# A change to a kernel

A Trainium2 kernel in raw Bass. Each change is traced through the code before it is run; then its result is given, and at the end why.

## The inputs

From the reference program:

~~~python
kernel_name = 'mk_macaron_d2_jaxref_r4_a6fd8c'
~~~

The reference program's inputs, by name, type and shape:

~~~text
L0_attn_hidden_states: float32 [2, 2048, 256]
L0_attn_in_proj_w: float32 [1024, 256]
L0_attn_conv_w: float32 [512, 1, 4]
L0_attn_conv_b: float32 [512]
L0_attn_x_proj_w: float32 [96, 512]
L0_attn_dt_proj_w: float32 [512, 64]
L0_attn_dt_proj_b: float32 [512]
L0_attn_dt_ln_w: float32 [64]
L0_attn_b_ln_w: float32 [16]
L0_attn_c_ln_w: float32 [16]
L0_attn_A_log: float32 [512, 16]
L0_attn_D: float32 [512]
L0_attn_out_proj_w: float32 [256, 512]
L0_ffn_W_exp: float32 [256, 1024]
L0_ffn_b_exp: float32 [1024]
L0_ffn_up_weights: float32 [10, 512, 2, 2]
L0_ffn_up_bias: float32 [1024]
L0_ffn_down_weights: float32 [10, 512, 2, 2]
L0_ffn_W_con: float32 [1024, 256]
L0_ffn_b_con: float32 [256]
L0_ffn_down_bias: float32 [256]
L1_attn_w_qkv: float32 [768, 256]
L1_attn_w_out: float32 [256, 256]
L1_ffn_gate_w: float32 [8, 256]
L1_ffn_fc1_w: float32 [8, 1024, 256]
L1_ffn_fc1_b: float32 [8, 1, 1024]
L1_ffn_fc2_w: float32 [8, 1024, 256]
L1_ffn_fc2_b: float32 [8, 1, 256]
~~~

## The kernel

This version passes the check below. Parts that the changes do not touch are left out, as marked.

~~~python
from contextlib import ExitStack
import concourse.bass as bass
from concourse import mybir
F32 = mybir.dt.float32
BF16 = mybir.dt.bfloat16
F32R = mybir.dt.float32r
I32 = mybir.dt.int32
ALU = mybir.AluOpType
ACT = mybir.ActivationFunctionType
AX = mybir.AxisListType
P = 128
BATCH, SEQ, D = 2, 2048, 256
TOK = BATCH * SEQ
KD = D // P
BLK = 512
NBLK = TOK // BLK
TPB = BLK // P
# ... lines 18 to 20 left out
FH = 1024
FM = FH // P
STAGES = 10
INNER, STATE, TAPS, RANK = 512, 16, 4, 64
IB = INNER // P
XD = RANK + 2 * STATE
HPAD = SEQ + TAPS - 1
HEADS, HD = 16, 16
HPB = P // HD
SPARSE = 64
NSTR = SEQ // SPARSE
QT = SEQ // P
# ... lines 33 to 37 left out
class Room:
    def __init__(self, nc, ctx, tag):
        self.nc, self.ctx, self.tag = nc, ctx, tag
    def sb(self, name, shape, dt=F32):
        return self.ctx.enter_context(self.nc.sbuf_tensor(f"{self.tag}_{name}", shape, dt))
    def ps(self, name, shape, dt=F32):
        return self.ctx.enter_context(self.nc.psum_tensor(f"{self.tag}_{name}", shape, dt))
    def sem(self, name):
        sem = self.nc.alloc_semaphore(f"{self.tag}_{name}")
        Room.sems.append(sem)
        return sem
# ... lines 49 to 59 left out
def low_part(engine, low, x, high):
    return engine.tensor_tensor(low, x, high.bitcast(F32), ALU.subtract)
# ... lines 62 to 105 left out
        xT = [r.sb(f"xT_{part}", [P, KD, n * P], F32R) for part in ("high", "low")]
# ... lines 107 to 111 left out
def fold_block(nc, g, a):
    with ExitStack() as ctx:
# ... lines 114 to 122 left out
        ps = [r.ps(f"ps{i}", [P, BLK]) for i in range(4)]
# ... lines 124 to 126 left out
        w_in = [[r.sem(f"w_{n}_in{b}") for b in range(2)] for n in ("up", "down")]
        dv = r.sem("dv")
        rows = r.sem("rows")
        turned = r.sem("turned")
# ... lines 131 to 174 left out
            nc.vector.tensor_copy(g["w_up"][:], mats[0][0][:]).then_inc(dv, 1)
# ... lines 176 to 201 left out
        def _(pe):
# ... lines 203 to 209 left out
            for m in range(FM):
# ... lines 211 to 215 left out
                if m % 2:
                    t.then_inc(turned, 1)
        @block.scalar
        def _(act):
            for m2 in range(FM // 2):
                act.wait_ge(turned, m2 + 1)
# ... lines 222 to 227 left out
def ffn_block(nc, tag, g, x_in, x_out):
    with ExitStack() as ctx:
# ... lines 230 to 234 left out
        hid_high, hid_low = (r.sb(f"hid_{part}", [P, FM, BLK], F32R) for part in ("high", "low"))
        y = r.sb("y", [P, TPB, D])
        up_w = [r.sb(f"up_{part}", [P, KD, FH], F32R) for part in ("high", "low")]
        down_w = [r.sb(f"down_{part}", [P, FM, D], F32R) for part in ("high", "low")]
        w_high, w_low = r.sem("w_high"), r.sem("w_low")
        h_ps = [r.ps(f"h_ps{i}", [P, BLK]) for i in range(3)]
        y_ps = [r.ps(f"y_ps{i}", [P, BLK])[:, 0:D] for i in range(3)]
        xb_ready, h_ps_ready, hid_ready, low_ready, y_ps_ready, y_ready, stored = (
            r.sem(n) for n in ("xb_ready", "h_ps_ready", "hid_ready", "low_ready", "y_ps_ready", "y_ready", "stored"))
        block = ctx.enter_context(nc.Block())
        LAST = NBLK - 1
        @block.sync
        def _(sp):
            def load(i):
                sp.dma_start(x[:], tiles(x_in, i)).then_inc(s["x_loaded"], 16)
            def store(i):
                sp.wait_ge(y_ready, TPB * (i + 1))
                sp.dma_start(tiles(x_out, i), y[:]).then_inc(stored, 16)
# ... lines 253 to 259 left out
            sp.wait_ge(stored, 16 * NBLK)
        @block.gpsimd
        def _(pool):
            def biased(i):
                pool.wait_ge(s["x_loaded"], 16 * (i + 1))
                pool.wait_ge(y_ready, TPB * i)
                nc.gpsimd.tensor_tensor(xb[:], x[:], g["half_bias"][:].unsqueeze(1).to_broadcast([P, TPB, D]),
                                        ALU.add).then_inc(xb_ready, 1)
# ... lines 268 to 271 left out
        def _(dve):
            def take_y(i):
                dve.wait_ge(xb_ready, i + 1)
                dve.wait_ge(stored, 16 * i)
                for j in range(TPB):
                    dve.wait_ge(y_ps_ready, TPB * i + j + 1)
                    nc.vector.scalar_tensor_tensor(out=y[:, j, :], in0=y_ps[j % 3], scalar=0.5,
                                                   in1=xb[:, j, :], op0=ALU.mult, op1=ALU.add)\
                        .then_inc(y_ready, 1)
            def hid_lows(i):
# ... lines 282 to 292 stand in the diff
                ln_low(nc, dve, i + 1, xT, xT_ps, s)
                take_y(i)
            hid_lows(LAST)
            take_y(LAST)
        @block.scalar
        def _(act):
            def take_xT(i):
                ln_high(nc, act, i, xT, xT_ps, s, h_ps_ready, FM * i)
            def gelu(i):
                act.wait_ge(low_ready, FM * i)
                act.wait_ge(y_ps_ready, TPB * i)
                for m in range(FM):
                    act.wait_ge(h_ps_ready, FM * i + m + 1)
                    for h in (hid_high, hid):
                        nc.scalar.activation(h[:, m, :], h_ps[m % 3][:], ACT.Gelu, bias=g["b_up"][:, m:m + 1],
                                             scale=1.0).then_inc(hid_ready, 1)
            for name, w in (("w_up", up_w), ("w_down", down_w)):
                nc.scalar.copy(w[0][:], g[name][:]).then_inc(w_high, 1)
# ... lines 311 to 316 left out
        def _(pe):
# ... lines 318 to 335 left out
            pe.wait_ge(w_low, 2)
# ... lines 337 to 342 left out
def inproj_block(nc, g, a, x_in, proj_T):
    with ExitStack() as ctx:
# ... lines 345 to 349 left out
        ws = [r.sb(f"w_{part}", [P, KD, 2 * INNER], F32R) for part in ("high", "low")]
        o = [r.sb(f"o{i}", [P, IB, BLK]) for i in range(2)]
        p_ps = [r.ps(f"p_ps{i}", [P, BLK]) for i in range(4)]
        w_in, w_high, w_low, p_ps_ready, o_ready, padded = (
            r.sem(n) for n in ("w_in", "w_high", "w_low", "p_ps_ready", "o_ready", "padded"))
        stored = [r.sem(f"stored{h}") for h in range(2)]
        block = ctx.enter_context(nc.Block())
        LAST = NBLK - 1
# ... lines 358 to 360 left out
        def _(sp):
            out3 = proj_T.rearrange("(k p) t -> p k t", p=P)
            def load(i):
                sp.dma_start(x[:], tiles(x_in, i)).then_inc(s["x_loaded"], 16)
# ... lines 365 to 399 left out
        def _(act):
# ... lines 401 to 413 left out
            nc.scalar.copy(ws[0][:], w[:]).then_inc(w_high, 1)
# ... lines 415 to 420 left out
        def _(pe):
            def project(i):
                pe.wait_ge(s["xT_ready"], KD * (i + 1))
                for m in range(NM):
                    pe.wait_ge(o_ready, NM * i + max(m - 3, 0))
# ... lines 426 to 429 left out
            pe.wait_ge(w_low, 1)
# ... lines 431 to 435 left out
def mamba_block(nc, g, a, x_in, proj_T, bc_T, x_out):
    with ExitStack() as ctx:
# ... lines 438 to 461 left out
        xdT = r.sb("xdT", [XD, BLK])
# ... lines 463 to 476 left out
        s = {n: r.sem(n) for n in names}
        gate_in = [r.sem(f"gate_in{b}") for b in range(2)]
        B_in = [r.sem(f"B_in{b}") for b in range(2)]
        C_in = [r.sem(f"C_in{b}") for b in range(2)]
        block = ctx.enter_context(nc.Block())
        LAST = NBLK - 1
        NORM = 9
        SOFT = 2 * IB + 2
# ... lines 485 to 492 stand in the diff
                eng.wait_ge(s[name], value)
        def all_steps(eng, step, end):
            step(0, 0, True, False)
            with eng.Fori(0, (NBLK - 2) // 2) as i:
                step(i * 2 + 1, 1, False, False)
# ... lines 498 to 502 left out
        def _(sp):
# ... lines 504 to 517 left out
            def store_bc(n):
                sp.wait_ge(s["xdT_ready"], n + 1)
                sp.dma_start(bc_T[:, bass.ds(n * BLK + BLK, BLK)], xdT[RANK:XD, :]).then_inc(s["bc_stored"], 16)
            def store_out(c):
                sp.wait_ge(s["o_ready"], TPB * (c + 1))
                sp.dma_start(tiles(x_out, c), xr[:]).then_inc(s["stored"], 16)
            def step(c):
# ... lines 525 to 536 left out
                if c:
                    store_out(c - 1)
                    sp.wait_ge(s["stored"], 16 * c)
                sp.dma_start(xr[:], tiles(x_in, c)).then_inc(s["x_loaded"], 16)
                if c < LAST:
                    load_quad(c + 1, 1)
            for dst, name in ((conv_w, "conv_w"), (w_x, "x_proj_T"), (w_out, "out_proj_T")):
                sp.dma_start(dst[:], a[name].rearrange("(k p) n -> p k n", p=P)).then_inc(s["w_in"], 16)
            for dst, name in ((conv_b, "conv_b"), (b_dt, "dt_bias"), (skip, "D")):
                sp.dma_start(dst[:], a[name]).then_inc(s["w_in"], 16)
            sp.dma_start(w_dt[:], a["dt_proj_T"]).then_inc(s["w_in"], 16)
            sp.dma_start(ln_w[:], a["xd_ln_w"]).then_inc(s["w_in"], 16)
            sp.dma_start(keep[:], a["keep"]).then_inc(s["w_in"], 16)
# ... lines 550 to 557 left out
            sp.wait_ge(s["stored"], 16 * NBLK)
        @block.gpsimd
        def _(pool):
            def norms(n):
# ... lines 562 to 593 left out
        def _(act):
            def make_u(n, p, half):
                if half == 0:
                    wait(act, "y_ready", FIN * IB * (n - 1))
                for k in (2 * half, 2 * half + 1):
                    act.wait_ge(s["conv_ps_ready"], IB * n + k + 1)
                    nc.scalar.activation(u[p][:, k, :], rot_ps[k % 2][:], ACT.Silu, bias=conv_b[:, k:k + 1],
                                         scale=1.0).then_inc(s["u_ready"], 1)
# ... lines 602 to 606 left out
            def soften(n, p, half):
# ... lines 608 to 616 left out
            def soft_exp(n):
                act.wait_ge(s["softened"], SOFT * n + 2 * IB)
                nc.scalar.activation(soft[:], soft[:], ACT.Exp, scale=-1.0).then_inc(s["softened"], 1)
            def soft_log(n):
                act.wait_ge(s["softened"], SOFT * n + 2 * IB + 1)
                nc.scalar.activation(soft[:], soft[:], ACT.Ln, bias=1.0).then_inc(s["softened"], 1)
            def step(c, q, first, last):
                for gi in range(NG):
# ... lines 625 to 628 left out
                    for m in range(QS):
                        n = quad * QS + m
                        nc.scalar.activation(dA[gi % 2][:, m, :], dt[q][:, k, :], ACT.Exp,
                                             scale=g["neg_A"][:, k, n:n + 1]).then_inc(s["dA_ready"], 1)
# ... lines 633 to 655 left out
        def _(dve):
            def norms(n):
# ... lines 658 to 671 left out
            def scale(n):
# ... lines 673 to 687 left out
            def take_out(c, pair):
# ... lines 689 to 742 left out
        def _(pe):
# ... lines 744 to 762 left out
            def turn(n):
# ... lines 764 to 821 left out
def route_block(nc, tag, g, a, x_in, slots_dram):
    with ExitStack() as ctx:
# ... lines 824 to 859 left out
        def wait(eng, sem, value):
            if not (isinstance(value, int) and value <= 0):
                eng.wait_ge(sem, value)
# ... lines 863 to 992 left out
        def _(pe):
            def turn(i):
# ... lines 995 to 1019 left out
def expert_block(nc, tag, g, a, slots_dram, done_dram):
    with ExitStack() as ctx:
# ... lines 1022 to 1042 left out
        def on(eng, name, value):
# ... lines 1044 to 1063 left out
                sp.dma_start(x[:], tiles(slots_dram, i)).then_inc(s["x_in"], 16)
            def store(i):
                sp.wait_ge(s["y_ready"], TPB * (i + 1))
                sp.dma_start(tiles(done_dram, i), y[:]).then_inc(s["stored"], 16)
# ... lines 1068 to 1086 left out
        def _(pool):
            def split(e, p, n, raw, halves, used, per):
# ... lines 1089 to 1091 left out
                high, low, raw = (t[:].rearrange(flat) for t in (*halves[p], raw))
# ... lines 1093 to 1105 left out
        def _(pe):
            def turn(i):
# ... lines 1108 to 1174 left out
        def _(dve):
# ... lines 1176 to 1179 left out
            def low_hid(i):
                for m in range(EM):
                    dve.wait_ge(s["hid_ready"], 2 * (EM * i + m + 1))
                    low_part(nc.vector, hid_low[:, m, :], hid[:, m, :], hid_high[:, m, :]).then_inc(s["low_ready"], 1)
            def take_y(i, e):
                dve.wait_ge(s["b2_in"], 16 * (e + 1))
                on(dve, "stored", 16 * i)
                for j in range(TPB):
                    dve.wait_ge(s["y_ps_ready"], TPB * i + j + 1)
                    nc.vector.tensor_tensor(y[:, j, :], y_ps[j % 3], b2[:], ALU.add).then_inc(s["y_ready"], 1)
# ... lines 1190 to 1201 left out
def combine_block(nc, tag, g, x_in, done_dram, x_out):
    with ExitStack() as ctx:
# ... lines 1204 to 1207 left out
        x_loaded = [r.sem(f"x_loaded{b}") for b in range(2)]
        stored = [r.sem(f"stored{b}") for b in range(2)]
        fetched = [r.sem(f"fetched{b}") for b in range(NB)]
        added = r.sem("added")
        block = ctx.enter_context(nc.Block())
        @block.sync
        def _(sp):
            def load(i):
                if i >= 2:
                    sp.wait_ge(stored[i % 2], 16 * (i // 2))
                sp.dma_start(x[i % 2][:], tiles(x_in, i)).then_inc(x_loaded[i % 2], 16)
            load(0)
            load(1)
            for i in range(NBLK):
                sp.wait_ge(added, 2 * TPB * (i + 1))
                sp.dma_start(tiles(x_out, i), x[i % 2][:]).then_inc(stored[i % 2], 16)
                if i + 2 < NBLK:
                    load(i + 2)
            for b in range(2):
                sp.wait_ge(stored[b], 16 * (NBLK // 2))
# ... lines 1228 to 1239 left out
        def _(dve):
            for i in range(NT):
# ... lines 1242 to 1244 left out
                for j in range(TOPK):
                    c = j * NT + i
                    if j:
                        dve.wait_ge(added, 2 * i + 1)
                    nc.vector.scalar_tensor_tensor(out=x[b][:, t, :], in0=got[j][i % NB][:],
                                                   scalar=g["share"][:, c:c + 1], in1=x[b][:, t, :],
                                                   op0=ALU.mult, op1=ALU.add).then_inc(added, 1)
# ... lines 1252 to 1258 stand in the diff
        s["minus_half"] = g["minus_half"]
        w = {n: r.sb(n, [P, KD, D]) for n in ("wq_T", "wk_T", "wv_T")}
# ... lines 1261 to 1269 stand in the diff
        LAST = NBLK - 1
# ... lines 1271 to 1276 stand in the diff
            for name, t in w.items():
                sp.dma_start(t[:], a[name].rearrange("(k p) n -> p k n", p=P)).then_inc(w_in, 16)
            for b in range(BATCH):
                for c in range(2 * D // P):
                    sp.dma_start(k_parts[c * P:(c + 1) * P, b * SPAD:b * SPAD + P],
                                 g["zeros"][:, 0:P]).then_inc(pad_stored, 16)
            def store(i, b):
# ... lines 1284 to 1289 stand in the diff
                                .then_inc(stored[n], 16)
            for lo, hi, b in PARTS:
                with sp.Fori(lo, hi) as i:
                    store(i, b)
# ... lines 1294 to 1304 stand in the diff
        @block.vector
        def _(dve):
# ... lines 1307 to 1319 stand in the diff
                low_part(nc.vector, ws[name][1][:], t[:], ws[name][0][:]).then_inc(w_low, 1)
            ln_low(nc, dve, 0, xT, xT_ps, s)
            for lo, hi, b in PARTS:
                with dve.Fori(lo, hi) as i:
                    ln_vector(nc, dve, i + 1, x, xn, stat, mv, s)
                    lows(i)
                    take_v(i, b)
                    ln_low(nc, dve, i + 1, xT, xT_ps, s)
            lows(LAST)
            take_v(LAST, 1)
        @block.scalar
        def _(act):
            def take_xT(i):
                ln_high(nc, act, i, xT, xT_ps, s, v_full, NV * i)
            def take_qk(i, b):
# ... lines 1335 to 1345 stand in the diff
                act.dma_start(x[:], tiles(x_in, i)).then_inc(s["x_loaded"], 16)
            act.wait_ge(w_in, 16 * 3)
            for name, t in w.items():
                nc.scalar.copy(ws[name][0][:], t[:]).then_inc(w_high, 1)
            take_xT(0)
# ... lines 1351 to 1363 left out
        def _(pe):
            def project(i, first):
                pe.wait_ge(s["xT_ready"], KD * (i + 1))
                for m in range(2 * KD):
                    if not first:
                        pe.wait_ge(qk_low, 2 * KD * (i - 1) + m + 1)
# ... lines 1370 to 1374 left out
                for m in range(NV):
                    if not first:
                        pe.wait_ge(v_taken, NV * (i - 1) + m + 1)
                    for j in range(2):
                        c = 2 * m + j
                        for k in range(KD):
                            t = product(nc, v_ps[m][:, j, :], [v[:, k, c * P:(c + 1) * P] for v in xT],
                                        [v[:, k, :] for v in ws["wv_T"]], k == 0, k == KD - 1)
                    t.then_inc(v_full, 1)
            pe.wait_ge(w_low, 3)
            ln_transpose(nc, pe, 0, xn, xT_ps, g["ident"], s)
            project(0, True)
# ... lines 1387 to 1393 stand in the diff
        wo_T = r.sb("wo_T", [P, KD, D])
        hmask = r.sb("hmask", [P, HPB])
        vmask = r.sb("vmask", [P, GH * HD])
        identb = r.sb("identb", [P, P], BF16)
        wmask = r.sb("wmask", [P, 2, 2 * W2], BF16)
        smask = r.sb("smask", [P, QT * NSTR], BF16)
        ones = r.sb("ones", [P, P], BF16)
        xr = r.sb("xr", [P, D])
        q = [r.sb(f"q{b}", [P, KD, P]) for b in range(2)]
# ... lines 1403 to 1409 stand in the diff
        shift_s = r.sb("shift_s", [P, HEADS])
        shift = r.sb("shift", [P, HEADS])
        den = [r.sb(f"den{b}", [P, HEADS]) for b in range(2)]
        den_s = r.sb("den_s", [P, HEADS])
        rden = r.sb("rden", [P, HEADS])
# ... lines 1415 to 1421 stand in the diff
        o = r.sb("o", [P, D])
# ... lines 1423 to 1439 stand in the diff
        def all_tiles(eng, tile):
            for b in range(BATCH):
                tile(b * QT, 0, b)
                with eng.Fori(0, QT // 2 - 1) as i:
                    tile(i * 2 + (b * QT + 1), 1, b)
                    tile(i * 2 + (b * QT + 2), 0, b)
                tile(b * QT + QT - 1, 1, b)
        def is_first(t):
            return isinstance(t, int) and t == 0
        def is_last(t):
            return isinstance(t, int) and t == LAST
        @block.sync
        def _(sp):
            for dst, src in ((hmask[:], a["hmask"]), (identb[:], a["identb"]), (ones[0:1, :], a["ones_row"]),
                             (smask[0:1, :], a["strided_masks"]),
                             (wmask[:].rearrange("p a c -> p (a c)"), a["window_masks"]), (vmask[:], a["vmask"]),
                             (wo_T[:], a["wo_T"].rearrange("(k p) n -> p k n", p=P))):
# ... lines 1457 to 1462 stand in the diff
                        k = k_parts.rearrange("(j o r) t -> o r j t", o=2, r=2 * HD)[o]
                        sp.dma_start(Kw[p][rows, :, :].bitcast(F32), k[:, :, bass.ds(t * P + b * P, W2)]).then_inc(qk_in[p], 16)
                        q3 = q_parts.rearrange("(j o r) t -> o r j t", o=2, r=3 * HD)[o]
                        sp.dma_start(qz[p][rows, :, o, :].bitcast(F32), q3[half * HD:half * HD + 2 * HD, :, bass.ds(t * P, P)])\
                            .then_inc(qk_in[p], 16)
# ... lines 1468 to 1477 stand in the diff
                    load_qk(t + 1, 1 - p, b + 1 if isinstance(t, int) and t % QT == QT - 1 else b)
                wait(sp, "o_ready", t)
                sp.dma_start(xr[:], x_in[bass.ds(t * P, P), :]).then_inc(s["xr_in"], 16)
                if not is_first(t):
                    sp.dma_start(x_out[bass.ds((t - 1) * P, P), :], o[:]).then_inc(s["stored"], 16)
            all_tiles(sp, tile)
            sp.wait_ge(s["o_ready"], NT)
            sp.dma_start(x_out[LAST * P:NT * P, :], o[:]).then_inc(s["stored"], 16)
            sp.wait_ge(s["stored"], 16 * NT)
        @block.gpsimd
        def _(pool):
            for p in range(2):
                nc.gpsimd.memset(qz[p][:].rearrange("p j o q -> p (j o q)").bitcast(F32), 0.0).then_inc(s["zeroed"], 1)
        @block.vector
        def _(dve):
            def strided_keys(b):
                for f in range(KD):
                    keys = qkv["kS"][:, f, b * NSTR:(b + 1) * NSTR]
                    nc.vector.tensor_tensor(Ks[b][:, f, :, :], keys.unsqueeze(1).to_broadcast([P, HPB, NSTR]),
# ... lines 1497 to 1503 stand in the diff
                nc.vector.tensor_reduce(top_s[:], Ss_ps[:].rearrange("p (h k) -> p h k", h=HEADS), AX.X, ALU.max)\
                    .then_inc(s["top_s_ready"], 1)
                dve.wait_ge(s["top_s_ready"], t + 1)
                nc.vector.tensor_scalar(shift_s[:], top_s[:], -0.25, None, ALU.mult).then_inc(s["shift_s_ready"], 1)
            def maxima(t, gr):
                h = slice(gr * GH, (gr + 1) * GH)
                dve.wait_ge(s["S_ready"], t * NGR + gr + 1)
                nc.vector.tensor_reduce(top_w[:, h], S_ps[gr % 2][:], AX.X, ALU.max).then_inc(s["tops"], 1)
                dve.wait_ge(s["tops"], t * NGR + gr + 1)
                dve.wait_ge(s["shift_s_ready"], t + 1)
                wait(dve, "exp_done", GH * ((t - 1) * NGR + gr + 1))
                nc.vector.scalar_tensor_tensor(out=shift[:, h], in0=top_w[:, h], scalar=-0.25, in1=shift_s[:, h],
                                               op0=ALU.mult, op1=ALU.min).then_inc(s["shifts"], 1)
            def shift_strided(t):
                wait(dve, "str_exp", t)
                dve.wait_ge(s["shifts"], (t + 1) * NGR)
                nc.vector.scalar_tensor_tensor(
                    out=str_in[:].rearrange("p (h k) -> p h k", h=HEADS),
# ... lines 1522 to 1532 stand in the diff
                    .then_inc(s["sums"], 1)
                dve.wait_ge(s["sums"], 2 * t + 1)
                dve.wait_ge(s["exp_done"], GH * NGR * (t + 1))
                nc.vector.tensor_tensor(den_s[:], den_s[:], den[p][:], ALU.add).then_inc(s["sums"], 1)
                dve.wait_ge(s["sums"], 2 * t + 2)
                wait(dve, "on_ready", t)
                nc.vector.reciprocal(rden[:], den_s[:]).then_inc(s["dens"], 1)
            def normalise(t):
# ... lines 1541 to 1549 stand in the diff
                dve.wait_ge(s["xr_in"], 16 * (t + 1))
                wait(dve, "stored", 16 * t)
                nc.vector.tensor_tensor(o[:], T_ps[1][:, 0:D], xr[:], ALU.add).then_inc(s["o_ready"], 1)
            dve.wait_ge(s["w_in"], 16 * N_IN)
            for b in range(BATCH):
# ... lines 1555 to 1557 left out
            def tile(t, p, b):
                for gr in range(NGR):
                    if gr < NGR - 1:
                        maxima(t, gr + 1)
                    elif not is_last(t):
                        strided_tops(t + 1)
                        maxima(t + 1, 0)
# ... lines 1565 to 1592 stand in the diff
                wait(act, "turned1", (t - 1) * NGR + gr + 1)
                if gr == 0:
                    wait(act, "dens", t - 1)
                for h in range(GH):
                    hh = gr * GH + h
                    nc.scalar.activation(probs[gr][:, h, :], S_ps[gr % 2][:, h, :], ACT.Exp,
                                         bias=shift[:, hh:hh + 1], scale=0.25,
                                         accum_out=den[p][:, hh:hh + 1]).then_inc(s["exp_done"], 1)
            def exp_strided(t):
                act.wait_ge(s["str_shifted"], t + 1)
# ... lines 1603 to 1613 stand in the diff
                nc.scalar.copy(PTs[:].rearrange("p h c -> p (h c)"), T_ps[1][:]).then_inc(s["PTs_taken"], 1)
            def take_OT(t):
                act.wait_ge(s["O_turned"], t + 1)
                wait(act, "out_ready", t)
                nc.scalar.copy(OT[:].rearrange("p k c -> p (k c)"), T_ps[1][:, 0:D]).then_inc(s["OT_taken"], 1)
            def tile(t, p, b):
                for gr in range(NGR):
                    if not is_first(t):
# ... lines 1622 to 1624 left out
                            take_OT(t - 1)
                    if gr < NGR - 1:
                        exps(t, p, gr + 1)
                    elif not is_last(t):
                        exps(t + 1, 1 - p, 0)
# ... lines 1630 to 1650 stand in the diff
                                 start=True, stop=False, skip_group_check=True)
                for f in range(KD):
                    m = nc.tensor.matmul(Ss_ps[:, f * D:(f + 1) * D], q[p][:, f, :],
# ... lines 1654 to 1663 stand in the diff
                                     wmask[:, 0 if first else 1, :], start=True, stop=False, skip_group_check=True)
                    for h in (2 * h2, 2 * h2 + 1):
                        hh = gr * GH + h
                        m = nc.tensor.matmul(S_ps[gr % 2][:, h, :], qz[p][:, hh // 2, hh % 2, :], Kw[p][:, hh // 2, :],
                                             start=False, stop=True, skip_group_check=True)
                m.then_inc(s["S_ready"], 1)
            def turn_P(t, gr, c):
                if c == 0:
                    pe.wait_ge(s["exp_done"], GH * (t * NGR + gr + 1))
                    wait(pe, "PT0_taken", t * NGR + gr)
                else:
                    wait(pe, "PT1_taken", t * NGR + gr)
                    if gr == 0:
                        wait(pe, "PTs_taken", t)
                    if gr == 2:
                        wait(pe, "o_ready", t)
                for h in range(GH):
                    m = nc.tensor.transpose(T_ps[c][:, h * P:(h + 1) * P], probs[gr][:, h, c * P:(c + 1) * P],
                                            g["ident"][:])
                m.then_inc(s[f"turned{c}"], 1)
            def gather_V(t, b, gr):
                pe.wait_ge(s["PT0_taken"], t * NGR + gr + 1)
                pe.wait_ge(s["PT1_taken"], t * NGR + gr + 1)
                if gr == 0:
                    wait(pe, "on_ready", t)
# ... lines 1689 to 1698 stand in the diff
                pe.wait_ge(s["PT1_taken"], (t + 1) * NGR)
                for gr in range(NGR):
                    m = nc.tensor.transpose(T_ps[1][:, gr * P:(gr + 1) * P], probs_s[:, gr * P:(gr + 1) * P],
                                            g["ident"][:])
                m.then_inc(s["str_turned"], 1)
            def gather_strided(t, b):
# ... lines 1705 to 1711 stand in the diff
                pe.wait_ge(s["on_ready"], t + 1)
                if not last:
                    pe.wait_ge(s["PT1_taken"], (t + 1) * NGR + 2)
                for k in range(KD):
                    m = nc.tensor.transpose(T_ps[1][:, k * P:(k + 1) * P], on[:, k * P:(k + 1) * P], g["ident"][:])
                m.then_inc(s["O_turned"], 1)
            def project_out(t):
                pe.wait_ge(s["OT_taken"], t + 1)
                for k in range(KD):
                    m = nc.tensor.matmul(T_ps[1][:, 0:D], OT[:, k, :], wo_T[:, k, :],
                                         start=(k == 0), stop=(k == KD - 1))
# ... lines 1723 to 1740 stand in the diff
                        turn_strided(t - 1)
                    if gr == 3 and not is_first(t):
                        turn_O(t - 1, False)
                    if turned:
                        turn_P(turned[0], turned[2], 0)
                    if gr == 3 and not is_first(t):
# ... lines 1747 to 1761 left out
            gather_V(LAST, BATCH - 1, NGR - 2)
            turn_P(LAST, NGR - 1, 1)
            turn_strided(LAST)
            gather_V(LAST, BATCH - 1, NGR - 1)
            gather_strided(LAST, BATCH - 1)
            turn_O(LAST, True)
            project_out(LAST)
# ... lines 1769 to 1780 stand in the diff
    Room.sems = []
    a = ins
    stream = [a["x"]] + [scratch(f"x{i}", (TOK, D)) for i in range(1, 6)] + [out.rearrange("b t d -> (b t) d")]
    proj_T = scratch("proj_T", (2 * INNER, BATCH * HPAD))
    bc_T = scratch("bc_T", (2 * STATE, TOK + BLK))
# ... lines 1786 to 1806 left out
def layouts(np, v):
# ... lines 1808 to 1810 left out
    return dict(
        x=v["L0_attn_hidden_states"].reshape(TOK, D),
        w_exp=v["L0_ffn_W_exp"], w_con_T=v["L0_ffn_W_con"].T, b_exp=v["L0_ffn_b_exp"][None],
        up_w=v["L0_ffn_up_weights"].transpose(0, 3, 2, 1).reshape(STAGES, 2 * FH),
        down_w=v["L0_ffn_down_weights"][::-1].transpose(0, 2, 3, 1).reshape(STAGES, 2 * FH),
# ... lines 1816 to 1824 left out
def constants(np):
# ... lines 1826 to 1831 left out
    before = np.where((col >= row) | (col % SPARSE == 0), 0, NEG)
# ... lines 1833 to 1835 left out
    return dict(
# ... lines 1837 to 1842 left out
        vmask=(row // NSTR == np.arange(GH * HD) // HD).astype(f32),
# ... lines 1844 to 1860 left out
~~~

## The check

Each version is built for the chip and then run in the instruction-level simulator with its race detector on. The run must end, and the outputs must be finite and agree with the reference within bounds. A version can fail by a data race, a semaphore race, a deadlock, NaN or inf, wrong values, a read of memory that it has not written, or a refusal by the build. The simulator fills memory that was never written with NaN and refuses most reads of bytes that still belong to an earlier tile.

## Change 1, to the kernel above

~~~diff
--- before.py
+++ after.py
@@ -282,11 +282,12 @@
                 for m in range(FM):
                     dve.wait_ge(hid_ready, 2 * (FM * i + m + 1))
                     low_part(nc.vector, hid_low[:, m, :], hid[:, m, :], hid_high[:, m, :]).then_inc(low_ready, 1)
-            for n, name, w in ((1, "w_up", up_w), (2, "w_down", down_w)):
-                dve.wait_ge(w_high, n)
-                low_part(nc.vector, w[1][:], g[name][:], w[0][:]).then_inc(w_low, 1)
             ln_vector(nc, dve, 0, x, xn, stat, mv, s)
+            dve.wait_ge(w_high, 1)
+            low_part(nc.vector, up_w[1][:], g["w_up"][:], up_w[0][:]).then_inc(w_low, 1)
             ln_low(nc, dve, 0, xT, xT_ps, s)
+            dve.wait_ge(w_high, 2)
+            low_part(nc.vector, down_w[1][:], g["w_down"][:], down_w[0][:]).then_inc(w_low, 1)
             with dve.Fori(0, LAST) as i:
                 ln_vector(nc, dve, i + 1, x, xn, stat, mv, s)
                 hid_lows(i)
@@ -485,8 +486,8 @@
         FIN = 2
         W_IN = 16 * 9
         out_ps = [xd_ps[:].rearrange("p j f -> p (j f)")[:, j * D:(j + 1) * D] for j in range(2)]
-        AT = dict(conv=(0, 1, 3, 4), out=(0, 10), silu=(3, 6), x_proj=5, norms=6, pool_norms=8, scale=7, turn=7,
-                  xdT=9, dt_proj=(8, 9), soften=(10, 11), soft_exp=12, soft_log=12, take_out=(4, 12))
+        AT = dict(conv=(0, 1, 3, 4), out=(2, 10), silu=(3, 6), x_proj=4, norms=6, pool_norms=8, scale=7, turn=7,
+                  xdT=9, dt_proj=(8, 9), soften=(10, 11), soft_exp=11, soft_log=12, take_out=(4, 12))
         proj3 = proj_T.rearrange("(k p) t -> p k t", p=P)
         def wait(eng, name, value):
             if not (isinstance(value, int) and value <= 0):
@@ -1252,7 +1253,7 @@
 SPAD = SEQ + P
 GH = 4
 NGR = HEADS // GH
-def qkv_block(nc, g, a, qkv, x_in, q_parts, k_parts):
+def qkv_block(nc, g, a, qkv, x_in, q_T, q_parts, k_parts):
     with ExitStack() as ctx:
         r = Room(nc, ctx, "qkv")
         x, xn, stat, mv, xT_ps, xT, s = ln_room(r)
@@ -1261,9 +1262,10 @@
         ws = {n: [r.sb(f"{n}_{part}", [P, KD, D], F32R) for part in ("high", "low")] for n in w}
         qk_ps = [r.ps(f"qk_ps{i}", [P, BLK]) for i in range(2 * KD)]
         v_ps = [r.ps(f"v_ps{i}", [P, 2, D]) for i in range(TPB // 2)]
+        q = r.sb("q", [P, KD, BLK])
         high, low = (r.sb(n, [P, 2 * KD, BLK], F32R) for n in ("high", "low"))
         stored = [r.sem(f"{n}_stored") for n in ("q", "k")]
-        pad_stored, qk_low = r.sem("pad_stored"), r.sem("qk_low")
+        pad_stored, qk_low, v_high = (r.sem(n) for n in ("pad_stored", "qk_low", "v_high"))
         w_in, w_high, w_low, qk_full, qk_taken, v_full, v_taken, padded = (
             r.sem(n) for n in ("w_in", "w_high", "w_low", "qk_full", "qk_taken", "v_full", "v_taken", "padded"))
         block = ctx.enter_context(nc.Block())
@@ -1271,6 +1273,7 @@
         BPB = NBLK // BATCH
         PARTS = [(0, BPB, 0), (BPB, LAST, 1)]
         NV = TPB // 2
+        STORES = (3 * KD + 1, 2 * KD)
         @block.sync
         def _(sp):
             sp.dma_start(x[:], tiles(x_in, 0)).then_inc(s["x_loaded"], 16)
@@ -1284,6 +1287,9 @@
                 for n, dram, pad, order in ((0, q_parts, 0, (high, low, high)), (1, k_parts, (b + 1) * P, (high, low))):
                     sp.wait_ge(qk_low, 2 * KD * i + (n + 1) * KD)
                     rows = dram.rearrange("(f h s d) t -> f s h d t", f=KD, s=len(order), d=HD)
+                    if n == 0:
+                        sp.dma_start(q_T.rearrange("(f p) t -> p f t", p=P)[:, :, bass.ds(i * BLK, BLK)], q[:])\
+                            .then_inc(stored[0], 16)
                     for f in range(KD):
                         for j, part in enumerate(order):
                             sp.dma_start(rows[f, j][:, :, bass.ds(i * BLK + pad, BLK)], part[:, n * KD + f, :].bitcast(F32))\
@@ -1294,11 +1300,12 @@
             store(LAST, 1)
             sp.wait_ge(pad_stored, 16 * BATCH * 2 * D // P)
             for n in range(2):
-                sp.wait_ge(stored[n], 16 * NBLK * KD * (3 - n))
+                sp.wait_ge(stored[n], 16 * NBLK * STORES[n])
         @block.gpsimd
         def _(pool):
             for b in range(BATCH):
-                nc.gpsimd.memset(qkv["v"][:, b * (QT + 1), :], 0.0).then_inc(padded, 1)
+                nc.gpsimd.memset(qkv["v"][:, b * (QT + 1)].rearrange("p h s d -> p (h s d)").bitcast(F32), 0.0)\
+                    .then_inc(padded, 1)
             with pool.Fori(0, NBLK) as i:
                 ln_gpsimd(nc, pool, i, mv, s)
             pool.wait_ge(padded, BATCH)
@@ -1307,13 +1314,16 @@
             def lows(i):
                 for m in range(2 * KD):
                     dve.wait_ge(qk_taken, 2 * KD * i + m + 1)
-                    dve.wait_ge(stored[m // KD], 16 * KD * (3 - m // KD) * i)
+                    dve.wait_ge(stored[m // KD], 16 * STORES[m // KD] * i)
                     low_part(nc.vector, low[:, m, :], qk_ps[m][:], high[:, m, :]).then_inc(qk_low, 1)
             def take_v(i, b):
                 for m in range(NV):
                     dve.wait_ge(v_full, NV * i + m + 1)
-                    nc.vector.tensor_copy(qkv["v"][:, bass.ds(i * TPB + (b + 1 + 2 * m), 2), :], v_ps[m][:])\
-                        .then_inc(v_taken, 1)
+                    v = v_ps[m][:].rearrange("p t (h d) -> p t h d", d=HD)
+                    both = qkv["v"][:, bass.ds(i * TPB + (b + 1 + 2 * m), 2)]
+                    nc.vector.tensor_copy(both[:, :, :, 0, :], v).then_inc(v_high, 1)
+                    dve.wait_ge(v_high, NV * i + m + 1)
+                    low_part(nc.vector, both[:, :, :, 1, :], v, both[:, :, :, 0, :]).then_inc(v_taken, 1)
             ln_vector(nc, dve, 0, x, xn, stat, mv, s)
             dve.wait_ge(w_high, 3)
             for name, t in w.items():
@@ -1335,11 +1345,12 @@
                 for m in range(2 * KD):
                     act.wait_ge(qk_full, 2 * KD * i + m + 1)
                     if m < KD:
-                        nc.scalar.copy(qkv["qT"][:, m, bass.ds(i * BLK, BLK)], qk_ps[m][:])
+                        act.wait_ge(stored[0], 16 * STORES[0] * i)
+                        nc.scalar.copy(q[:, m, :], qk_ps[m][:])
                     else:
                         nc.scalar.copy(qkv["kS"][:, m - KD, bass.ds(i * (BLK // SPARSE), BLK // SPARSE)],
                                        qk_ps[m][:, 0:BLK:SPARSE])
-                    act.wait_ge(stored[m // KD], 16 * KD * (3 - m // KD) * i)
+                    act.wait_ge(stored[m // KD], 16 * STORES[m // KD] * i)
                     nc.scalar.copy(high[:, m, :], qk_ps[m][:]).then_inc(qk_taken, 1)
             def load_x(i):
                 act.wait_ge(s["ln"], LN_OPS * i)
@@ -1387,7 +1398,7 @@
             with pe.Fori(1, NBLK) as i:
                 ln_transpose(nc, pe, i, xn, xT_ps, g["ident"], s)
                 project(i, False)
-def attend_block(nc, g, a, qkv, q_parts, k_parts, x_in, x_out):
+def attend_block(nc, g, a, qkv, q_T, q_parts, k_parts, x_in, x_out):
     with ExitStack() as ctx:
         r = Room(nc, ctx, "att")
         W2 = 2 * P
@@ -1403,7 +1414,7 @@
         qz = [r.sb(f"qz{b}", [P, HEADS // 2, 2, P], F32R) for b in range(2)]
         Kw = [r.sb(f"Kw{b}", [P, HEADS // 2, W2], F32R) for b in range(2)]
         Ks = [r.sb(f"Ks{b}", [P, KD, HPB, NSTR]) for b in range(BATCH)]
-        vrows = [r.sb(f"vrows{b}", [P, NGR, GH * HD]) for b in range(BATCH)]
+        vrows = r.sb("vrows", [P, HEADS, 2, HD])
         Vs = [r.sb(f"Vs{b}", [P, NGR, GH * HD]) for b in range(BATCH)]
         top_s = r.sb("top_s", [P, HEADS])
         top_w = r.sb("top_w", [P, HEADS])
@@ -1415,7 +1426,8 @@
         probs = [r.sb(f"probs{b}", [P, GH, W2]) for b in range(NGR)]
         str_in = r.sb("str_in", [P, HEADS * NSTR])
         probs_s = r.sb("probs_s", [P, HEADS * NSTR])
-        PT = [r.sb(f"PT{b}", [P, 2, GH, P]) for b in range(2)]
+        PT = [r.sb(f"PT{b}", [P, 2, GH, P], F32R) for b in range(2)]
+        PT_low = [r.sb(f"PT_low{b}", [P, 2, GH, P], F32R) for b in range(2)]
         PTs = r.sb("PTs", [P, NGR, P])
         on = r.sb("on", [P, D])
         OT = r.sb("OT", [P, KD, P])
@@ -1423,17 +1435,17 @@
         S_ps = [r.ps(f"S_ps{b}", [P, GH, W2]) for b in range(2)]
         Ss_ps = r.ps("Ss_ps", [P, BLK])
         T_ps = [r.ps(f"T_ps{b}", [P, BLK]) for b in range(2)]
-        O_ps = r.ps("O_ps", [P, BLK])
-        names = ("w_in vrows_in Ks_ready Vs_ready q_ready zeroed Ss_ready S_ready top_s_ready shift_s_ready "
-                 "tops shifts exp_done str_shifted str_exp str_turned PTs_taken turned0 turned1 PT0_taken "
-                 "PT1_taken PV_done O_ready sums dens on_ready O_turned OT_taken out_ready o_ready xr_in "
+        O_ps = r.ps("O_ps", [P, HEADS, 2, HD])
+        names = ("w_in vrows_in Ks_ready Vs_ready Vs_sum zeroed Ss_ready S_ready top_s_ready shift_s_ready "
+                 "tops shifts exp_done str_shifted str_exp str_turned PTs_taken turned0 turned1 PT0_high "
+                 "PT1_high PT0_taken PT1_taken O_sum PV_done O_ready sums dens on_ready O_turned OT_taken out_ready o_ready xr_in "
                  "stored").split()
         s = {n: r.sem(n) for n in names}
         qk_in = [r.sem(f"qk_in{b}") for b in range(2)]
         block = ctx.enter_context(nc.Block())
         LAST = NT - 1
         N_IN = 7
-        QK_IN = 16 * 8
+        QK_IN = 16 * 9
         def wait(eng, name, value):
             if not (isinstance(value, int) and value <= 0):
                 eng.wait_ge(s[name], value)
@@ -1457,6 +1469,8 @@
                 sp.dma_start(dst, src).then_inc(s["w_in"], 16)
             def load_qk(t, p, b):
                 wait(sp, "S_ready", NGR * (t - 1))
+                sp.dma_start(q[p][:], q_T.rearrange("(f p) t -> p f t", p=P)[:, :, bass.ds(t * P, P)])\
+                    .then_inc(qk_in[p], 16)
                 for o in range(2):
                     for half in range(2):
                         rows = slice(o * 64 + half * 32, o * 64 + half * 32 + 32)
@@ -1468,10 +1482,12 @@
             sp.wait_ge(s["zeroed"], 2)
             load_qk(0, 0, 0)
             for b in range(BATCH):
+                wait(sp, "Vs_sum", b)
                 for c in range(GH):
                     for h in range(2):
-                        dst = vrows[b][c * NSTR + h:(c + 1) * NSTR:2, :, :].rearrange("p g d -> p (g d)")
-                        sp.dma_start(dst, qkv["v"][h * SPARSE:h * SPARSE + 1, b * (QT + 1) + 1:(b + 1) * (QT + 1), :])\
+                        dst = vrows[c * NSTR + h:(c + 1) * NSTR:2].rearrange("p g s d -> p (g s d)")
+                        src = qkv["v"][h * SPARSE:h * SPARSE + 1, b * (QT + 1) + 1:(b + 1) * (QT + 1)]
+                        sp.dma_start(dst, src.rearrange("p t g s d -> p t (g s d)").bitcast(F32))\
                             .then_inc(s["vrows_in"], 16)
             def tile(t, p, b):
                 if not is_last(t):
@@ -1497,7 +1513,11 @@
                                             hmask[:].unsqueeze(2).to_broadcast([P, HPB, NSTR]), ALU.mult)\
                         .then_inc(s["Ks_ready"], 1)
             def strided_values(b):
-                nc.vector.tensor_tensor(Vs[b][:], vrows[b][:], vmask[:].unsqueeze(1).to_broadcast([P, NGR, GH * HD]),
+                dve.wait_ge(s["vrows_in"], 16 * GH * 2 * (b + 1))
+                nc.vector.tensor_tensor(Vs[b][:].rearrange("p g (h d) -> p (g h) d", d=HD), vrows[:, :, 0, :],
+                                        vrows[:, :, 1, :], ALU.add).then_inc(s["Vs_sum"], 1)
+                dve.wait_ge(s["Vs_sum"], b + 1)
+                nc.vector.tensor_tensor(Vs[b][:], Vs[b][:], vmask[:].unsqueeze(1).to_broadcast([P, NGR, GH * HD]),
                                         ALU.mult).then_inc(s["Vs_ready"], 1)
             def strided_tops(t):
                 dve.wait_ge(s["Ss_ready"], t + 1)
@@ -1522,11 +1542,12 @@
                     in0=Ss_ps[:].rearrange("p (h k) -> p h k", h=HEADS), scalar=0.25,
                     in1=shift[:].unsqueeze(2).to_broadcast([P, HEADS, NSTR]),
                     op0=ALU.mult, op1=ALU.add).then_inc(s["str_shifted"], 1)
-            def take_PT0(t, gr):
-                dve.wait_ge(s["turned0"], t * NGR + gr + 1)
-                wait(dve, "PV_done", t * NGR + gr - 1)
-                nc.vector.tensor_copy(PT[gr % 2][:, 0].rearrange("p h c -> p (h c)"), T_ps[0][:])\
-                    .then_inc(s["PT0_taken"], 1)
+            def lows(t, gr):
+                for c in range(2):
+                    dve.wait_ge(s[f"PT{c}_high"], t * NGR + gr + 1)
+                    wait(dve, "PV_done", t * NGR + gr - 1)
+                    low_part(nc.vector, PT_low[gr % 2][:, c].rearrange("p h c -> p (h c)"), T_ps[c][:],
+                             PT[gr % 2][:, c].rearrange("p h c -> p (h c)")).then_inc(s[f"PT{c}_taken"], 1)
             def denominators(t, p):
                 dve.wait_ge(s["str_exp"], t + 1)
                 nc.vector.tensor_reduce(den_s[:], probs_s[:].rearrange("p (h k) -> p h k", h=HEADS), AX.X, ALU.add)\
@@ -1541,9 +1562,12 @@
                 dve.wait_ge(s["O_ready"], t + 1)
                 dve.wait_ge(s["dens"], t + 1)
                 wait(dve, "O_turned", t)
-                nc.vector.tensor_tensor(on[:].rearrange("p (h d) -> p h d", h=HEADS),
-                                        O_ps[:, 0:D].rearrange("p (h d) -> p h d", h=HEADS),
-                                        rden[:].unsqueeze(2).to_broadcast([P, HEADS, HD]), ALU.mult)\
+                heads = on[:].rearrange("p (h d) -> p h d", h=HEADS)
+                nc.vector.tensor_copy(heads, O_ps[:, :, 0, :]).then_inc(s["O_sum"], 1)
+                dve.wait_ge(s["O_sum"], 2 * t + 1)
+                nc.vector.tensor_tensor(heads, O_ps[:, :, 1, :], heads, ALU.add).then_inc(s["O_sum"], 1)
+                dve.wait_ge(s["O_sum"], 2 * t + 2)
+                nc.vector.tensor_tensor(heads, heads, rden[:].unsqueeze(2).to_broadcast([P, HEADS, HD]), ALU.mult)\
                     .then_inc(s["on_ready"], 1)
             def output(t):
                 dve.wait_ge(s["out_ready"], t + 1)
@@ -1565,28 +1589,24 @@
                     if gr == 2:
                         shift_strided(t)
                         if is_first(t):
-                            dve.wait_ge(s["vrows_in"], 16 * BATCH * GH * 2)
                             for seq in range(BATCH):
                                 strided_values(seq)
                     if gr:
-                        take_PT0(t, gr - 1)
+                        lows(t, gr - 1)
                     elif not is_first(t):
-                        take_PT0(t - 1, NGR - 1)
+                        lows(t - 1, NGR - 1)
                         denominators(t - 1, 1 - p)
                     if gr == 1 and not is_first(t):
                         normalise(t - 1)
                     if gr == 3 and not is_first(t):
                         output(t - 1)
             all_tiles(dve, tile)
-            take_PT0(LAST, NGR - 1)
+            lows(LAST, NGR - 1)
             denominators(LAST, 1)
             normalise(LAST)
             output(LAST)
         @block.scalar
         def _(act):
-            def take_q(t, p):
-                wait(act, "Ss_ready", t - 1)
-                nc.scalar.copy(q[p][:], qkv["qT"][:, :, bass.ds(t * P, P)]).then_inc(s["q_ready"], 1)
             def exps(t, p, gr):
                 act.wait_ge(s["shifts"], t * NGR + gr + 1)
                 wait(act, "turned0", (t - 1) * NGR + gr + 1)
@@ -1603,11 +1623,11 @@
                 wait(act, "str_turned", t)
                 wait(act, "dens", t)
                 nc.scalar.activation(probs_s[:], str_in[:], ACT.Exp).then_inc(s["str_exp"], 1)
-            def take_PT1(t, gr):
-                act.wait_ge(s["turned1"], t * NGR + gr + 1)
+            def high(t, gr, c):
+                act.wait_ge(s[f"turned{c}"], t * NGR + gr + 1)
                 wait(act, "PV_done", t * NGR + gr - 1)
-                nc.scalar.copy(PT[gr % 2][:, 1].rearrange("p h c -> p (h c)"), T_ps[1][:])\
-                    .then_inc(s["PT1_taken"], 1)
+                nc.scalar.copy(PT[gr % 2][:, c].rearrange("p h c -> p (h c)"), T_ps[c][:])\
+                    .then_inc(s[f"PT{c}_high"], 1)
             def take_PTs(t):
                 act.wait_ge(s["str_turned"], t + 1)
                 wait(act, "O_ready", t)
@@ -1630,21 +1650,21 @@
                     if gr == 2:
                         exp_strided(t)
                     if gr:
-                        take_PT1(t, gr - 1)
+                        high(t, gr - 1, 0)
+                        high(t, gr - 1, 1)
                     elif not is_first(t):
-                        take_PT1(t - 1, NGR - 1)
-                    if gr == 0 and not is_last(t):
-                        take_q(t + 1, 1 - p)
-            take_q(0, 0)
+                        high(t - 1, NGR - 1, 0)
+                        high(t - 1, NGR - 1, 1)
             exps(0, 0, 0)
             all_tiles(act, tile)
-            take_PT1(LAST, NGR - 1)
+            high(LAST, NGR - 1, 0)
+            high(LAST, NGR - 1, 1)
             take_PTs(LAST)
             take_OT(LAST)
         @block.tensor
         def _(pe):
-            def scores_strided(t, p, b):
-                pe.wait_ge(s["q_ready"], t + 1)
+            def scores_strided(t, p, b, half):
+                pe.wait_ge(qk_in[p], QK_IN * (half + 1))
                 wait(pe, "str_shifted", t)
                 nc.tensor.matmul(Ss_ps[:], ones[0:1, :], smask[0:1, bass.ds((t - b * QT) * NSTR, NSTR)]
                                  .unsqueeze(1).to_broadcast([1, HEADS, NSTR]),
@@ -1654,10 +1674,8 @@
                                          Ks[b][:, f, :, :].rearrange("p h k -> p (h k)"),
                                          start=False, stop=True, skip_group_check=True)
                 m.then_inc(s["Ss_ready"], 1)
-            def scores(t, p, b, half, gr):
+            def scores(t, p, b, gr):
                 first = isinstance(t, int) and t % QT == 0
-                if gr == 0:
-                    pe.wait_ge(qk_in[p], QK_IN * (half + 1))
                 wait(pe, "exp_done", GH * (t * NGR + gr - 1))
                 for h2 in range(2):
                     nc.tensor.matmul(S_ps[gr % 2][:, 2 * h2:2 * h2 + 2, :].rearrange("p h c -> p (h c)"), identb[:],
@@ -1689,10 +1707,11 @@
                 for c in range(2):
                     for h in range(GH):
                         hh = gr * GH + h
-                        m = nc.tensor.matmul(O_ps[:, hh * HD:(hh + 1) * HD], PT[gr % 2][:, c, h, :],
-                                             qkv["v"][:, bass.ds(t + (b + c), 1), hh * HD:(hh + 1) * HD]
-                                             .rearrange("p a d -> p (a d)"),
-                                             start=(gr == 0 and c == 0 and h == 0), stop=False, skip_group_check=True)
+                        v = qkv["v"][:, bass.ds(t + (b + c), 1), hh, :, :].rearrange("p a s d -> p (a s d)")
+                        nc.tensor.matmul(O_ps[:, hh, :, :].rearrange("p s d -> p (s d)"), PT[gr % 2][:, c, h, :], v,
+                                         start=(gr == 0 and c == 0 and h == 0), stop=False, skip_group_check=True)
+                        m = nc.tensor.matmul(O_ps[:, hh, 0, :], PT_low[gr % 2][:, c, h, :], v[:, 0:HD],
+                                             start=False, stop=False, skip_group_check=True)
                 m.then_inc(s["PV_done"], 1)
             def turn_strided(t):
                 pe.wait_ge(s["str_exp"], t + 1)
@@ -1705,7 +1724,7 @@
                 pe.wait_ge(s["PTs_taken"], t + 1)
                 pe.wait_ge(s["Vs_ready"], BATCH)
                 for gr in range(NGR):
-                    m = nc.tensor.matmul(O_ps[:, gr * GH * HD:(gr + 1) * GH * HD], PTs[:, gr, :], Vs[b][:, gr, :],
+                    m = nc.tensor.matmul(O_ps[:, gr * GH:(gr + 1) * GH, 0, :], PTs[:, gr, :], Vs[b][:, gr, :],
                                          start=False, stop=True, skip_group_check=True)
                 m.then_inc(s["O_ready"], 1)
             def turn_O(t, last):
@@ -1723,18 +1742,18 @@
                 m.then_inc(s["out_ready"], 1)
             pe.wait_ge(s["w_in"], 16 * N_IN)
             pe.wait_ge(s["Ks_ready"], KD * BATCH)
-            scores_strided(0, 0, 0)
-            scores(0, 0, 0, 0, 0)
+            scores_strided(0, 0, 0, 0)
+            scores(0, 0, 0, 0)
             def tile(t, p, b, half):
                 last = is_last(t)
                 prev_b = b - 1 if isinstance(t, int) and t % QT == 0 else b
                 next_b = b + 1 if isinstance(t, int) and t % QT == QT - 1 else b
                 for gr in range(NGR):
                     if gr < NGR - 1:
-                        scores(t, p, b, half, gr + 1)
+                        scores(t, p, b, gr + 1)
                     elif not last:
-                        scores_strided(t + 1, 1 - p, next_b)
-                        scores(t + 1, 1 - p, next_b, half + p, 0)
+                        scores_strided(t + 1, 1 - p, next_b, half + p)
+                        scores(t + 1, 1 - p, next_b, 0)
                     before = [(t, b, gr - n) if gr >= n else (t - 1, prev_b, gr - n + NGR) for n in (1, 2)]
                     turned, used = [None if is_first(t) and gr < n else v for n, v in zip((1, 2), before)]
                     if gr == 1 and not is_first(t):
@@ -1769,12 +1788,12 @@
 def attention(nc, g, a, x_in, x_out):
     with ExitStack() as ctx:
         r = Room(nc, ctx, "qkv_out")
-        qkv = dict(qT=r.sb("qT", [P, KD, TOK]), kS=r.sb("kS", [P, KD, BATCH * NSTR]),
-                   v=r.sb("v", [P, BATCH * (QT + 1), D]))
+        qkv = dict(kS=r.sb("kS", [P, KD, BATCH * NSTR]), v=r.sb("v", [P, BATCH * (QT + 1), HEADS, 2, HD], F32R))
+        q_T = nc.dram_tensor("q_T", (D, TOK), F32).ap()
         q_parts = nc.dram_tensor("q_parts", (3 * D, TOK), F32).ap()
         k_parts = nc.dram_tensor("k_parts", (2 * D, BATCH * SPAD), F32).ap()
-        qkv_block(nc, g, a, qkv, x_in, q_parts, k_parts)
-        attend_block(nc, g, a, qkv, q_parts, k_parts, x_in, x_out)
+        qkv_block(nc, g, a, qkv, x_in, q_T, q_parts, k_parts)
+        attend_block(nc, g, a, qkv, q_T, q_parts, k_parts, x_in, x_out)
 def macaron_program(nc, out, ins):
     def scratch(name, shape):
         return nc.dram_tensor(name, shape, F32).ap()
~~~

### Trace

**Step 1. Hunks in order.**
- ffn DVE: the two weight `low_part` calls move after `ln_vector(0)`, with `ln_low(0)` between them (`w_high`, `w_low`).
- mamba: `AT` slots change: `out` 0 to 2, `x_proj` 5 to 4, `soft_exp` 12 to 11.
- qkv: new SBUF `q`, DRAM `q_T`, semaphore `v_high`, constant `STORES=(7, 4)`; `v` becomes F32R with a (high, low) axis.
- attend buffers: one shared `vrows`, F32R `PT` plus `PT_low`, `O_ps` as `[P, 16, 2, 16]`; `QK_IN` becomes 16*9.
- attend SP: `q` loaded from `q_T`; `vrows` loads wait on `Vs_sum`.
- attend DVE: two-op `strided_values`, `take_PT0` replaced by `lows`, three-op `normalise`.
- attend ACT: `take_q` gone, `take_PT1` replaced by `high` for c = 0 and 1.
- attend PE: `scores_strided` takes the `qk_in` wait; `gather_V` issues two matmuls per head and half.
- attention: `qT` removed, `v` doubled, `q_T` added.

**Step 2. ffn order.** DVE now raises `w_low` to 1, runs `ln_low(0)`, then raises it to 2. PE has `pe.wait_ge(w_low, 2)`. If PE's transpose of block 0 came only after that wait, `ln_low(0)` could never be fed. The lines on both sides of the PE wait (318 to 335, 337 to 342) are left out, so the place of that transpose is not visible. This stays open.

**Step 3. mamba slots.** `soft_exp` needs `SOFT * n + 2 * IB` increments, and the second half of `soften` is also in slot 11. Whether `soften` stands ahead of it in the ACT step is in lines 633 to 655, left out. `x_proj` on PE may have to wait for `silu` in slot 6; those PE lines are left out too. Nothing can be concluded here.

**Step 4. qkv counts.** For n = 0 the stores are one `q_T` DMA plus KD*3 = 6, which is 7; for n = 1, KD*2 = 4. This matches `STORES`, and SP ends on `16 * NBLK * STORES[n]`. ACT rewrites `q` only after `stored[0]` reaches 16*7*i, so all earlier stores have landed. SP reads `q` after `qk_low` reaches 4i+2. That follows `low_part` of m = 1, which waits `qk_taken` 4i+2, incremented by the ACT copy issued after both `q` copies. The `q` copies have no increment of their own, but the Trainium skill's PSUM page calls the ScalarE queue strict FIFO, and the later copy's completion is what is awaited. The chain covers the access to that extent.

**Step 5. `take_v`.** The high copy increments `v_high` to 2i+m+1, DVE waits for it, and the low subtraction then increments `v_taken`. PE rewrites `v_ps[m]` only after `v_taken`. The subtraction has one PSUM input and one SBUF input, which is legal: the skill forbids only a second PSUM tensor input on VectorE. The GpSimd memset goes to SBUF only.

**Step 6. Space.** `v` is 34*512*4 = 69632 bytes and `qT` loses 32768. `PT_low` adds 8192. The attend buffers come to about 92.5 KB, with `v` and `kS` about 163 KB. The global buffers are unseen; against roughly 208 KiB usable, about 50 KB is left for them. PSUM: `S_ps` 4 banks, `Ss_ps` 1, `T_ps` 2, `O_ps` 2048 bytes = 1. Eight banks, as before.

**Step 7. `O_ps` accumulation.** The first matmul (gr = 0, c = 0, h = 0) starts the group and clears the whole bank's bits. Each head's 32 columns are then overwritten once and accumulated after. The `PT_low` matmul adds onto the 16 columns already set, and `gather_strided` adds onto half 0. The sum is high*high + low*high in half 0 and high*low in half 1. `normalise` adds the halves with waits `O_sum` 2t+1 and 2t+2, each op having at most one PSUM tensor input. PE restarts the bank after `on_ready`, incremented last. The arithmetic is as intended.

**Step 8. `q` and `vrows`.** Four (o, half) pairs with two DMAs each make 8, plus the `q` load, 9: `QK_IN` agrees. The load of b = 1 into `vrows` waits `Vs_sum` 1, which DVE raises after reading the first load. On DVE `strided_values` runs at t = 0, gr = 2, and SP reaches `tile(0)` only after `Vs_sum` is 1. By then DVE needs block 0's `q` and keys, loaded by `load_qk(0, 0, 0)`, and nothing that SP loads in `tile(0)`. No cycle here.

**Step 9. `T_ps` handover at t = 0.** The chain is now PE `turn_P` (`turned{c}`), ACT `high` (`PT{c}_high`), DVE `lows` (`PT{c}_taken`). PE rewrites `T_ps[c]` after `PT{c}_taken`, which comes after both readers, and ACT and DVE read the bank in sequence, so no bank collision is seen. At gr = 1 PE turns group 0, ACT runs `high(0, 0, 0)` and `high(0, 0, 1)`, and DVE runs `lows(0, 0)`. At gr = 3 the call is `lows(0, 2)`. It needs `PT1_high` 3, hence `turned1` 3. In `turn_P(0, 2, 1)`, `wait(pe, "o_ready", t)` with t = 0 is skipped. Tile 0 goes through.

**Step 10. The same at t = 1, gr = 3.** Does `lows(1, 2)` depend on anything DVE does later? DVE order at gr = 3 is `strided_tops(2)`, `maxima(2, 0)`, then `lows(t, gr - 1)`, then
`if gr == 3 and not is_first(t): output(t - 1)`.
- `lows(1, 2)`, c = 1: `dve.wait_ge(s["PT1_high"], 4 + 2 + 1)`, that is 7.
- `PT1_high` 7 comes from ACT `high(1, 2, 1)`, which waits `turned1` 7.
- `turned1` is incremented once per `turn_P(..., 1)`. Four in tile 0 plus groups 0, 1 and 2 of tile 1 make 7, so the seventh is `turn_P(1, 2, 1)`.
- That call runs `if gr == 2: wait(pe, "o_ready", t)`, i.e. `o_ready` >= 1.
- `o_ready` is incremented only in `output`, so it needs `output(0)`, which DVE issues after `lows(1, 2)`.

**Step 11. Can the ring be broken?** DVE waits for ACT, ACT for PE, PE for `output(0)`, which stands behind the waiting instruction in DVE's own in-order stream. The left-out PE lines decide only where `turn_P(1, 2, 1)` is issued; its `o_ready` wait is printed inside the function. No earlier `output` exists: the only other call is `output(LAST)` after the loop. In the earlier code `take_PT0(1, 2)` needed only `turned0`, from the c = 0 branch, which has no `o_ready` wait, and ACT served `T_ps[1]`, so `output(0)` was reached. Folding c = 1 into the DVE step ahead of `output` closes the cycle.

**Step 12. Weighing.** The attend cycle is met on every schedule at the second query tile, before any attention output is compared. The ffn and mamba reorderings remain unresolved, and where they could fail visibly it would also be by engines waiting on each other. Counts, accumulation and operand legality held in the qkv and attend hunks, as far as printed. The forecast is that DVE, ACT and PE stop at t = 1, gr = 3, and the run does not end.

Verdict before the run: it deadlocks (chance of passing: 3 in 100).

### Result

The version deadlocked.

~~~text
DeadlockException: Deadlock detected!
simulate(): machine quiescent with 13 timeline(s) still parked — deadlock:
  Core 0: DVE waits for ACT, ACT waits for PE, PE waits for DVE.
  The program has branches, so an instruction said to be still to come may never run.
  Core 0: DVE is stuck at I-11156 (EventSemaphore, just before kernel.py:61): att_PT1_high (Sem189) is 6 and must be >= 7. ACT I-11827 (TensorCopy, kernel.py:1629) adds 1 on each pass of its loop, and ACT is stuck in that loop at I-11892; 28 more instructions would add to it.
  Core 0: ACT is stuck at I-11892 (EventSemaphore, just before kernel.py:1629): att_turned1 (Sem187) is 6 and must be >= 7. PE I-12566 (Matmult, kernel.py:1699) adds 1 on each pass of its loop, and PE is stuck in that loop at I-12870; 28 more instructions would add to it.
  Core 0: PE is stuck at I-12870 (Matmult, kernel.py:1699): att_o_ready (Sem201) is 0 and must be >= 1. DVE I-11163 (TensorTensor, kernel.py:1576) would add 1, but comes 4 instructions after I-11156, where DVE is stuck; 7 more instructions would add to it.
  Core 0: SP is stuck at I-18220
~~~

## Trying a fix

Steps 10 and 11 found this ring: DVE at I-11156 needs att_PT1_high 7, ACT at I-11892 att_turned1 7, PE at I-12870 att_o_ready 1, whose DVE increment I-11163 follows four instructions later. The repair must issue `output(t - 1)` before `lows(t, 2)`.

~~~diff
--- before.py
+++ after.py
@@ -1592,4 +1592,6 @@
                             for seq in range(BATCH):
                                 strided_values(seq)
+                    if gr == 3 and not is_first(t):
+                        output(t - 1)
                     if gr:
                         lows(t, gr - 1)
@@ -1599,6 +1601,4 @@
                     if gr == 1 and not is_first(t):
                         normalise(t - 1)
-                    if gr == 3 and not is_first(t):
-                        output(t - 1)
             all_tiles(dve, tile)
             lows(LAST, NGR - 1)
~~~

`output(0)` needs `out_ready` 1. That rests on `turn_O(0, False)`, which needs `PT1_taken` 6 from `lows(1, 1)` in the preceding step, and on `take_OT(0)`. PE is stopped beyond these, inside `turn_P(1, 2, 1)`, so nothing in that chain should need `lows(1, 2)`. No count or buffer changes. The remaining risk is a race or wrong values in the high and low sums that the stop hid; the counts traced through them agree. Chance of passing: 88 in 100.

The patched version passed the check.

The pass bears out the cause for the printed order, in the simulator's check; the patched version was not run on a chip. The patch cures the ring. The try's "must issue `output(t - 1)` before `lows(t, 2)`" is stricter than the ring: only the c = 1 part has to follow `output(t - 1)`. The patch gives up the freedom of the c = 0 part to precede it; splitting `lows` by c would keep that. That PE had passed `project_out(0)`, as the forecast implies, rested on left-out lines; the pass supports it, since PE's order is unchanged and `output(0)` still needs `out_ready` 1 before `turn_P(1, 2, 1)` can go on. No run tested the change's other hunks alone.

## Why change 1 failed

An engine stopped at a wait cannot issue a later increment of its own stream; the code's in-order waits give this rule. Before the change, `take_PT0(1, 2)` waited for `turned0` and `PV_done`, and ACT alone emptied `T_ps[1]` of the turned window probabilities, so DVE reached `output(0)`. The ring lies in the program's semaphores, so a chip would hang too (not run); the Trainium skill's debugging page lists unsatisfiable waits as a usual cause.

The trace in hindsight. Steps 10 and 11 decided it.

Step 11 is false in "`take_PT0(1, 2)` needed only `turned0`": it also waited for `PV_done` >= 5, whose fifth increment comes from `gather_V` of tile 1's group 0. The conclusion that `output(0)` was reached still holds.

The space sum in step 6 rested on unseen global buffers; the build accepted it. Steps 2 and 3 rested on left-out ffn and mamba lines. The failing run reached attention's second tile, and the patched version alters neither reordering and passed, so those doubts close as far as the check goes.

To carry over. When a change adds or moves a wait in an engine's stream, follow that wait through the other engines, and check that no increment it needs stands later in the waiting engine's own stream, taking a trip where "skip at t = 0" waits are live.
